# A change to a kernel

A Trainium2 kernel in raw Bass. Each change is traced through the code before it is run; then its result is given, and at the end why.

## The inputs

The reference program's inputs, by name, type and shape:

~~~text
L0_attn_x: float32 [2, 1024, 512]
L0_attn_Wqkv: float32 [512, 384]
L0_attn_bqkv: float32 [384]
L0_attn_Wo: float32 [128, 512]
L0_attn_bo: float32 [512]
L0_ffn_gate_qweight: int32 [64, 1376]
L0_ffn_gate_scales: float32 [4, 1376]
L0_ffn_gate_qzeros: int32 [4, 172]
L0_ffn_gate_g_idx: int32 [512]
L0_ffn_up_qweight: int32 [64, 1376]
L0_ffn_up_scales: float32 [4, 1376]
L0_ffn_up_qzeros: int32 [4, 172]
L0_ffn_up_g_idx: int32 [512]
L0_ffn_down_qweight: int32 [172, 512]
L0_ffn_down_scales: float32 [10, 512]
L0_ffn_down_qzeros: int32 [10, 64]
L0_ffn_down_g_idx: int32 [1376]
~~~

## The kernel

This version passes the check below. Parts that the changes do not touch are left out, as marked.

~~~python
from contextlib import ExitStack
import numpy as np
import concourse.bass as bass
from concourse import mybir
F32 = mybir.dt.float32
F32R = mybir.dt.float32r
BF16 = mybir.dt.bfloat16
I32 = mybir.dt.int32
ALU = mybir.AluOpType
ACT = mybir.ActivationFunctionType
AX_X = mybir.AxisListType.X
P = 128
TOKENS, HID, INTER = 2048, 512, 1376
PACK, BITS, GROUP = 8, 4, 128
ROWS = 512
ROUNDS = TOKENS // ROWS
RT = ROWS // P
KT = HID // P
NT = -(-INTER // P)
GK, GD = HID // GROUP, INTER // GROUP
HEAD = HID // 4
SEQ = 1024
QT = SEQ // P
EPS = 1e-5
SCALE = float(np.float32(1.0) / np.sqrt(np.float32(HEAD)))
PASSES = ((0, 0), (0, 1), (1, 0))
UNITS = 3 * NT
QSLOTS = 6
ITEM_QKV = UNITS
ITEM_O = UNITS + KT
ITEM_FFN = (0, UNITS + KT + 1)
Z_ROW = 32
def width(i):
    return min(P, INTER - i * P)
def macaron(nc, x, w_qkv, b_qkv, w_o, b_o, packed, scales, zeros, g_idx, ident, shifts, groups, out):
    ctx = ExitStack()
    with ctx:
        at = [-(-nc.sbuf_base // 64) * 64]
        def place(name, shape, dtype, offset=None):
            size = int(np.prod(shape[1:])) * (2 if dtype == BF16 else 4)
            t = nc.alloc_sbuf_tensor_at(name, shape, dtype, offset=at[0] if offset is None else offset)
            if offset is None:
                at[0] += -(-size // 32) * 32
            return t
        wgu_at = at[0]
        wgu = place("wgu", [P, NT, 2, 2, KT, P], F32R)
        wd_at = at[0]
# ... lines 48 to 54 left out
        qs = place("qs", [P, QSLOTS, KT, P], I32)
        wf = place("wf", [P, 2, KT * P], F32)
        wi = place("wi", [P, KT * P], BF16)
        tab = [place("tab_gate", [P, INTER], BF16), place("tab_up", [P, INTER], BF16), place("tab_down", [P, HID], BF16)]
        oh_gu = place("oh_gu", [P, 2, HID], BF16)
        oh_d = place("oh_d", [P, INTER], BF16)
        idt = place("idt", [P, P], F32)
        shift = place("shift", [P, 1], I32)
        grp = place("grp", [P, 2], F32)
        bqkv = place("bqkv", [P, 3], F32)
        stats = place("stats", [P, RT, 6], F32)
        mv = place("mv", [P, RT, 2], F32)
        rstd = place("rstd", [P, RT], F32)
        mhalf = place("mhalf", [P, RT], F32)
        spare = place("spare", [P, 1], F32)
        assert at[0] <= nc.sbuf_usable_end, at[0]
        tmp_at = wd_at + 5 * 2 * HID * 4
        idx = place("idx", [P, 2 * HID + INTER], I32, tmp_at)
        idf = place("idf", [P, 2 * HID + INTER], F32, tmp_at + 9600)
        cut = [wd_at + 2 * 2 * HID * 4]
        def scratch(name, shape, dtype):
            t = place(name, shape, dtype, cut[0])
            cut[0] += -(-int(np.prod(shape[1:])) * (2 if dtype == BF16 else 4) // 32) * 32
            return t
        SC = GK * INTER // P
        ZP = 16
        ZC = GK * INTER // PACK // ZP
        SP_D, SC_D = 8 * GD, HID // 8
        ZP_D, ZC_D = 4 * GD, HID // PACK // 4
        cuts = []
# ... lines 85 to 90 left out
                scratch(f"zq_{kind}", [P, z_c], I32)[0:z_p, :],
                scratch(f"zi_{kind}", [P, z_c, PACK], I32)[0:z_p, :, :],
                scratch(f"zb_{kind}", [P, z_c, PACK], BF16)[0:z_p, :, :]))
        assert cut[0] <= tmp_at
        wq = place("wq", [P, 2, KT, 3 * HEAD], F32R, qs_at)
        over = [wgu_at + 3 * 2 * 2 * KT * P * 4]
        def place_over(name, shape, dtype):
            t = place(name, shape, dtype, over[0])
            over[0] += int(np.prod(shape[1:])) * 4
            return t
# ... lines 101 to 117 left out
        def x_rows(t):
            return xn_odd if isinstance(t, int) and t in (5, 7) else xn
        def x_turned(t):
            return xT_odd if isinstance(t, int) and t in (5, 7) else xT
        XN_LOADS = {6: 5, 7: 2, 8: 6}
        ps = ctx.enter_context(nc.psum_tensor("ps", [P, 8, 512], F32))
        TURN_BANK = (2, 3, 0, 1)
        Z_BANK, S_BANK, DOWN_BANK = 2, 3, 4
        def turn_bank(t, k):
            return 4 + k if isinstance(t, int) and t == 0 else TURN_BANK[k]
        PT_BANK, PV_BANK, OUT_BANK, VT_BANK = 2, 0, 1, 3
        V_BANK, Q_BANK, K_BANK = 4, 5, 6
        stream = nc.dram_tensor("stream", [2 * TOKENS, HID], F32, kind="Internal").ap()
        def sem(name):
            return ctx.enter_context(nc.semaphore(name))
        d_small, d_scr, d_zr, d_idx, d_xn, d_xn_odd, d_wo, d_bo = (
            sem(n) for n in ("d_small", "d_scr", "d_zr", "d_idx", "d_xn", "d_xn_odd", "d_wo", "d_bo"))
        d_q = [sem(f"d_q{n}") for n in range(QSLOTS)]
        d_tab = [sem(f"d_tab{n}") for n in range(3)]
        d_wf = [sem(f"d_wf{n}") for n in range(2)]
        d_x0 = [sem(f"d_x0{n}") for n in range(RT)]
        d_res = [sem(f"d_res{n}") for n in range(RT)]
# ... lines 140 to 145 left out
        s_h, s_hlo, s_xlo, s_sum, s_bn, s_var, s_ln, s_int, s_unp, s_wf, s_tab, s_oh = (
            sem(n) for n in ("s_h", "s_hlo", "s_xlo", "s_sum", "s_bn", "s_var", "s_ln", "s_int", "s_unp", "s_wf", "s_tab", "s_oh"))
        s_qkvlo, s_max, s_nmx, s_plo, s_olo, s_rinv, s_last = (
            sem(n) for n in ("s_qkvlo", "s_max", "s_nmx", "s_plo", "s_olo", "s_rinv", "s_last"))
        s_cst, s_rstd, s_wlo, s_xb, s_att = (sem(n) for n in ("s_cst", "s_rstd", "s_wlo", "s_xb", "s_att"))
        def by_dve(b, j):
            return b == 1 and j >= QT - 2
        def out_bank(b, j):
            return DOWN_BANK + j % 2 if by_dve(b, j) else OUT_BANK
        def f32(ap):
            return ap.bitcast(F32)
        def unit(u):
            return u % 3, u // 3
# ... lines 159 to 163 left out
        def unit_weights(u, half):
            m, i = unit(u)
            if m == 2:
                return wd[0:width(i), i, half, :]
            return wgu[:, i, half, m, :, 0:width(i)]
# ... lines 169 to 174 left out
        dst_of = (stream[0:TOKENS, :], out)
        def row_tiles(dram, first):
            return dram[bass.ds(first, ROWS), :].rearrange("(r p) c -> p r c", p=P)
        block = ctx.enter_context(nc.Block())
        @block.sync
        def _(sp):
            def load_round(dram, first, t):
                odd = x_rows(t) is xn_odd
                sp.wait_ge(s_turn, KT * (t - (1 if odd or t in (6, 8) else 0)) if isinstance(t, int) else KT * t)
                sp.dma_start(x_rows(t)[:, :, :], row_tiles(dram, first)).then_inc(d_xn_odd if odd else d_xn, 16)
            def load_residual(dram, first, t, slots=range(RT)):
                for r in slots:
# ... lines 187 to 189 left out
            def load_units(phase, units):
                for u in units:
                    n = UNITS * phase + u
                    m, i = unit(u)
                    s = n % QSLOTS
                    if u >= QSLOTS:
                        sp.wait_ge(s_int, n - QSLOTS + 1)
                    kt = range(1) if m == 2 else range(KT)
                    for k in kt:
                        if m == 2:
                            rows = packed[2][i * 16:i * 16 + width(i) // PACK, :]
                            dst = unit_view(u, qs[:, s, :, :].rearrange("p k c -> p (k c)"))
                        else:
                            rows = packed[m][k * 16:(k + 1) * 16, i * P:i * P + width(i)]
                            dst = qs[:, s, k, 0:width(i)]
                        n_rows, n_cols = rows.shape
                        src = rows.rearrange("r (o c) -> r o c", o=1).to_broadcast([n_rows, PACK, n_cols])
                        sp.dma_start(dst, src).then_inc(d_q[s], 16)
            def store_round(dram, first, f):
                for r in range(RT):
                    row = first + r * P
                    count = RT * f + r + 1
                    if not isinstance(count, int):
                        count = sp.to_reg(count)
                        sp.wait_ge(s_tab, 5)
                    sp.wait_ge(s_sum, count)
                    sp.dma_start(dram[bass.ds(row, P), :], xres[:, r, :]).then_inc(d_st[r], 16)
            def flat(ap, n_cols):
                return ap.rearrange("g n -> (g n)").rearrange("(p c) -> p c", c=n_cols)
            (sc_gu, _, _, parts_gu, zq_gu, _, zb_gu), (sc_d, _, _, parts_d, zq_d, _, zb_d) = cuts
            for m in range(2):
                sp.dma_start(sc_gu[:, m * SC:(m + 1) * SC], flat(scales[m], SC)).then_inc(d_scr, 16)
            for m in range(2):
                sp.dma_start(zq_gu[m * ZP:(m + 1) * ZP, :], flat(zeros[m], ZC)).then_inc(d_zr, 16)
            sp.dma_start(idt[:, :], ident).then_inc(d_small, 16)
            load_units(0, [0])
            def table(m, parts, zb_rows, g):
                for j in range(3):
                    sp.dma_start(tab[m][j * g:(j + 1) * g, :], parts[:, j, :]).then_inc(d_tab[m], 16)
                sp.dma_start(tab[m][Z_ROW:Z_ROW + g, :], zb_rows.rearrange("p c j -> p (c j)")).then_inc(d_tab[m], 16)
            sp.wait_ge(s_tab, 14)
            for m in range(2):
                table(m, parts_gu[:, :, m * SC:(m + 1) * SC], zb_gu[m * ZP:(m + 1) * ZP, :, :], GK)
            load_units(0, [1])
            sp.dma_start(sc_d, flat(scales[2], SC_D)).then_inc(d_scr, 16)
            sp.dma_start(zq_d, flat(zeros[2], ZC_D)).then_inc(d_zr, 16)
            load_units(0, [2])
            sp.wait_ge(s_tab, 28)
            table(2, parts_d, zb_d, GD)
            load_units(0, [3])
            def ffn(phase):
                src, dst = (x, stream[TOKENS:2 * TOKENS, :])[phase], (stream[0:TOKENS, :], out)[phase]
                t0, f0 = 8 * phase, 4 * phase
                load_round(src, ROWS, t0 + 1)
                if phase == 0:
                    for r in range(RT):
                        sp.dma_start(xres[:, r, :], src[r * P:(r + 1) * P, :]).then_inc(d_res[r], 16)
                    load_units(0, range(4, UNITS))
                else:
                    load_residual(src, 0, t0)
                    load_units(1, range(QSLOTS, UNITS))
                store_round(dst, 0, f0)
                with sp.Fori(0, ROUNDS - 2) as before:
                    c = before + 1
                    load_round(src, ROWS * (c + 1), t0 + c + 1)
                    load_residual(src, ROWS * c, t0 + c)
                    store_round(dst, ROWS * c, f0 + c)
                c = ROUNDS - 1
                if phase == 0:
                    load_round(stream, 0, t0 + ROUNDS)
                load_residual(src, ROWS * c, t0 + c)
                if phase == 0:
                    for k in range(KT):
                        item = ITEM_QKV + k
                        sp.wait_ge(s_wlo, item - 1)
                        sp.dma_start(wf[:, item % 2, 0:3 * HEAD], w_qkv[k * P:(k + 1) * P, :]).then_inc(d_wf[item % 2], 16)
                    sp.wait_ge(s_up, NT * c + 4)
                    load_round(stream, ROWS, 5)
                    sp.wait_ge(s_up, NT * c + 6)
                    sp.wait_ge(s_wlo, ITEM_O - 1)
                    sp.dma_start(wf[:, ITEM_O % 2, :], w_o).then_inc(d_wo, 16)
                    sp.dma_start(bo[:, :], b_o.rearrange("(o n) -> o n", o=1).to_broadcast([P, HID])).then_inc(d_bo, 16)
                store_round(dst, ROWS * c, f0 + c)
# ... lines 273 to 304 left out
        def _(pe):
            def product(bank_ap, lhs, rhs, first, last):
                for n, (a, b) in enumerate(PASSES):
                    mm = pe.matmul(bank_ap, lhs(a), rhs(b), start=first and n == 0, stop=last and n == 2)
                return mm
            def turn(t, kts):
                for k in kts:
                    for r in range(RT):
                        mm = pe.transpose(ps[:, turn_bank(t, k), r * P:(r + 1) * P], x_rows(t)[:, r, k * P:(k + 1) * P],
                                          idt[:, :])
                    mm.then_inc(s_turn, 1)
            def gate_up(i, m, pair, kts=range(KT)):
                w = width(i)
                for k in kts:
                    mm = product(ps[0:w, 2 * pair + m, :], lambda h: wgu[:, i, h, m, k, 0:w], lambda h: xT[:, h, k, :],
                                 k == 0, k == KT - 1)
                if k == KT - 1:
                    mm.then_inc((s_gate, s_up)[m], 1)
            def down(i, n):
                w = width(i)
# ... lines 325 to 329 left out
            def scales_zeros(phase, u):
                if u >= UNITS:
                    return
                m, i = unit(u)
                w = width(i)
                if u:
                    if phase == 0 and u == 2:
                        pe.wait_ge(s_oh, 8)
                        pe.wait_ge(d_tab[2], 64)
                    pe.wait_ge(s_wf, UNITS * phase + u)
                g = (GK, GK, GD)[m]
                for rows, bank in ((slice(Z_ROW, Z_ROW + g), Z_BANK), (slice(0, 3 * g), S_BANK)):
                    if m == 2:
                        mm = pe.matmul(ps[0:w, bank, :], oh_d[rows, i * P:i * P + w], tab[2][rows, :], start=True, stop=True)
                    else:
                        for k in range(KT):
                            mm = pe.matmul(ps[:, bank, k * P:k * P + w], oh_gu[rows, m, k * P:(k + 1) * P],
                                           tab[m][rows, i * P:i * P + w], start=True, stop=True)
                mm.then_inc(s_sz, 1)
            def ffn_round(phase, c, dequant, turn_next):
                f, t, item = 4 * phase + c, 8 * phase + c, ITEM_FFN[phase]
                pe.wait_ge(s_xlo, KT * (t + 1))
                if dequant and phase == 0:
                    pe.wait_ge(d_tab[1], 64)
                    scales_zeros(phase, 1)
                for i in range(NT):
                    n = NT * f + i
                    pair = 0 if dequant else i % 2
                    if dequant:
                        pe.wait_ge(s_wlo, item + 3 * i + 1)
                        if i:
                            pe.wait_ge(s_h, n)
                    elif i >= 2:
                        pe.wait_ge(s_h, n - 1)
                    if dequant and i == 0:
                        for m in range(2):
                            if m:
                                pe.wait_ge(s_wlo, item + 2)
                            for half in range(2):
                                gate_up(0, m, pair, (2 * half, 2 * half + 1))
                                scales_zeros(phase, 2 + 2 * m + half)
                        continue
                    gate_up(i, 0, pair)
                    if dequant:
                        scales_zeros(phase, 3 * i + 3)
                        pe.wait_ge(s_wlo, item + 3 * i + 2)
                    gate_up(i, 1, pair)
                    if dequant:
                        scales_zeros(phase, 3 * i + 4)
                    if i == 0:
                        continue
                    if i == NT - 1:
                        break
                    if i == 1:
                        if not dequant:
                            pe.wait_ge(s_sum, RT * f)
                        elif phase:
                            pe.wait_ge(s_last, 2)
                    if dequant:
                        pe.wait_ge(s_wlo, item + 3 * (i - 1) + 3)
                    down(i - 1, n - 1)
                    if dequant:
                        scales_zeros(phase, 3 * i + 5)
                n = NT * f + NT - 1
                if turn_next:
                    pe.wait_ge(s_ln, RT * (t + 2))
                    if dequant:
                        pe.wait_ge(s_wf, UNITS * (phase + 1))
                    else:
                        pe.wait_ge(s_h, n)
                    turn(t + 1, (0, 1))
                if dequant:
                    pe.wait_ge(s_wlo, item + UNITS)
                down(NT - 2, n - 1)
                if turn_next:
                    pe.wait_ge(s_h, n + 1)
                    turn(t + 1, (2, 3))
                down(NT - 1, n)
# ... lines 408 to 471 left out
            def project(b, j):
                g = j // 2
                pe.wait_ge(s_olo, 4 * b + g + 1)
                if j and not by_dve(b, j):
                    pe.wait_ge(s_out, QT * b + j)
                product(ps[:, out_bank(b, j), :], lambda h: oT[:, g % 2, h, (j % 2) * P:(j % 2 + 1) * P],
                        lambda h: wo[:, h, :], True, True).then_inc(s_proj, 1)
            pe.wait_ge(d_small, 64)
            pe.wait_ge(s_ln, RT)
            turn(0, range(KT))
            pe.wait_ge(d_tab[0], 64)
            pe.wait_ge(s_oh, 4)
            scales_zeros(0, 0)
            ffn_round(0, 0, True, True)
            with pe.Fori(1, ROUNDS) as c:
                ffn_round(0, c, False, True)
# ... lines 488 to 527 left out
        def _(act):
            def x_hi(t, kts=range(KT)):
                for k in kts:
                    act.wait_ge(s_turn, KT * t + k + 1)
                    act.activation(x_turned(t)[:, 0, k, :], ps[:, turn_bank(t, k), :], ACT.Copy).then_inc(s_xhi, 1)
# ... lines 533 to 538 left out
            def ffn_round(phase, c, dequant, turn_next, last_of_first=False):
                f, t = 4 * phase + c, 8 * phase + c
                if dequant and phase == 0:
                    w_hi(phase, 0)
                    w_hi(phase, 1)
                for i in range(NT):
                    n = NT * f + i
                    w = width(i)
                    pair = 0 if dequant else i % 2
                    act.wait_ge(s_gate, n + 1)
                    if not dequant or phase or i >= 2:
                        act.wait_ge(s_hlo, n - 1)
                    act.activation(hs[0:w, i % 2, :], ps[0:w, 2 * pair, :], ACT.Silu).then_inc(s_silu, 1)
                    if dequant:
                        for u in (2, 3) if i == 0 else (3 * i + 3,):
                            w_hi(phase, u)
                    act.wait_ge(s_h, n + 1)
                    if not dequant or phase or i >= 2:
                        act.wait_ge(s_down, n - 1)
                    act.activation(hT[0:w, i % 2, 0, :], hs[0:w, i % 2, :], ACT.Copy).then_inc(s_hhi, 1)
                    if dequant:
                        w_hi(phase, 3 * i + 4)
                        w_hi(phase, 3 * i + 5)
                    if last_of_first and 1 <= i <= KT:
                        slot = (ITEM_QKV + i - 1) % 2
                        act.wait_ge(d_wf[slot], 16 * ((i + 1) // 2))
                        act.activation(wq[:, 0, i - 1, :], wf[:, slot, 0:3 * HEAD], ACT.Copy).then_inc(s_whi, 1)
                if turn_next:
                    x_hi(t + 1)
            for r in range(RT):
                act.dma_start(xn[:, r, :], x[r * P:(r + 1) * P, :]).then_inc(d_x0[r], 16)
            n_idx = Z_ROW + GD
            for m, cols in enumerate((slice(0, HID), slice(HID, 2 * HID), slice(2 * HID, 2 * HID + INTER))):
                n = cols.stop - cols.start
                act.dma_start(idx[0:n_idx, cols], g_idx[m].rearrange("(o n) -> o n", o=1).to_broadcast([n_idx, n]))\
                   .then_inc(d_idx, 16)
            act.dma_start(grp[:, :], groups).then_inc(d_small, 16)
            act.dma_start(shift[:, :], shifts).then_inc(d_small, 16)
            act.dma_start(bqkv[:, :], b_qkv.rearrange("(j p) -> p j", p=P), allow_slow_non_contiguous=True).then_inc(d_small, 16)
            x_hi(0)
            ffn_round(0, 0, True, True)
            with act.Fori(1, ROUNDS - 1) as c:
                ffn_round(0, c, False, True)
            ffn_round(0, ROUNDS - 1, False, True, last_of_first=True)
            act.wait_ge(d_wo, 16)
            act.activation(wo[:, 0, :], wf[:, ITEM_O % 2, :], ACT.Copy).then_inc(s_whi, 1)
            def p_hi(b, j):
                m, g = QT * b + j, j // 2
                for half in range(2):
                    act.wait_ge(s_pturn, 2 * m + half + 1)
                    if g >= 2 and j % 2 == 0 and half == 0:
                        act.wait_ge(s_pv, 4 * b + g - 1)
                    act.activation(pT[:, g % 2, 0, 4 * half:4 * half + 4, (j % 2) * P:(j % 2 + 1) * P],
                                   ps[:, PT_BANK + half, :].rearrange("p (k c) -> p k c", k=4), ACT.Copy).then_inc(s_phi, 1)
# ... lines 593 to 606 left out
            def v_bias(a):
                act.wait_ge(s_qkv, 3 * a + 1)
                act.activation(vt[:, :], ps[:, V_BANK, :], ACT.Identity, bias=bqkv[:, 2:3]).then_inc(s_qkvhi, 1)
# ... lines 610 to 658 left out
        def _(dve):
            def ln_stats(t, tiles, n_load=None):
                if n_load is not None:
                    dve.wait_ge(d_xn_odd if x_rows(t) is xn_odd else d_xn, 16 * n_load)
                for r in tiles:
                    if isinstance(t, int) and t == 0:
                        dve.wait_ge(d_x0[r], 16)
                    dve.bn_stats(stats[:, r, :], x_rows(t)[:, r, :]).then_inc(s_bn, 1)
            def ln_var(t):
                dve.wait_ge(s_bn, RT * (t + 1))
                dve.memset(spare[:, :], 0.0)
                for r in range(RT):
                    aggr = dve.bn_aggr(mv[:, r, :], stats[:, r, :])
                aggr.then_inc(s_var, 1)
                dve.wait_ge(s_var, 2 * t + 1)
                dve.tensor_scalar(rstd[:, :], mv[:, :, 1], EPS, None, ALU.add).then_inc(s_var, 1)
            def ln_apply(t, tiles):
                dve.wait_ge(s_rstd, t + 1)
                for r in tiles:
                    dve.tensor_scalar(x_rows(t)[:, r, :], x_rows(t)[:, r, :], mv[:, r, 0:1], rstd[:, r:r + 1],
                                      ALU.subtract, ALU.mult).then_inc(s_ln, 1)
            def x_lo(t, kts=range(KT)):
                dst = x_turned(t)
                for k in kts:
                    dve.wait_ge(s_xhi, KT * t + k + 1)
                    dve.tensor_tensor(out=dst[:, 1, k, :], in0=ps[:, turn_bank(t, k), :], in1=f32(dst[:, 0, k, :]),
                                      op=ALU.subtract).then_inc(s_xlo, 1)
            def unpack(phase, u):
                if u >= UNITS:
                    return
                n = UNITS * phase + u
                s = n % QSLOTS
                dve.wait_ge(d_q[s], q_ready[n])
                flat = unit_view(u, qs[:, s, :, :].rearrange("p k c -> p (k c)"))
                dve.tensor_scalar(flat, flat, shift[0:flat.shape[0], 0:1], 15, ALU.logical_shift_right,
                                  ALU.bitwise_and).then_inc(s_unp, 1)
            def dequantise(phase, u):
                if u >= UNITS:
                    return
                n, item = UNITS * phase + u, ITEM_FFN[phase] + u
                flat = unit_view(u, qs[:, n % QSLOTS, :, :].rearrange("p k c -> p (k c)"))
                dve.wait_ge(s_unp, n + 1)
                dve.wait_ge(s_sz, n + 1)
                dve.tensor_tensor(out=unit_view(u, wi[:, :]), in0=flat, in1=unit_view(u, ps[:, Z_BANK, :]),
                                  op=ALU.subtract).then_inc(s_int, 1)
                dve.wait_ge(s_int, n + 1)
                if item >= 2:
                    dve.wait_ge(s_wlo, item - 1)
                dve.tensor_tensor(out=unit_view(u, wf[:, item % 2, :]), in0=unit_view(u, wi[:, :]),
                                  in1=unit_view(u, ps[:, S_BANK, :]), op=ALU.mult).then_inc(s_wf, 1)
                unpack(phase, u + 1)
            def ffn_round(phase, c, dequant, turn_next, last_of_first=False):
                f, t = 4 * phase + c, 8 * phase + c
                if dequant and phase == 0:
                    dequantise(phase, 1)
                    dve.wait_ge(d_scr, 48)
                    cut_scales(*cuts[1])
                    dve.wait_ge(d_zr, 48)
                    unpack_zeros(*cuts[1])
                    one_hot_down()
                for i in range(NT):
                    n = NT * f + i
                    w = width(i)
                    pair = 0 if dequant else i % 2
                    if dequant:
                        for u in (2, 3, 4) if i == 0 else (3 * i + 3,):
                            dequantise(phase, u)
                    dve.wait_ge(s_up, n + 1)
                    dve.wait_ge(s_silu, n + 1)
                    dve.tensor_tensor(out=hs[0:w, i % 2, :], in0=hs[0:w, i % 2, :], in1=ps[0:w, 2 * pair + 1, :],
                                      op=ALU.mult).then_inc(s_h, 1)
                    if dequant and i:
                        dequantise(phase, 3 * i + 4)
                    if turn_next:
                        if i in (2, 3):
                            ln_stats(t + 1, (2 * i - 4, 2 * i - 3), (c + 1 if phase == 0 else c + 7) if i == 2 else None)
                        if i == 4:
                            ln_var(t + 1)
                        if i in (5, 6):
                            ln_apply(t + 1, (2 * i - 10, 2 * i - 9))
                    if last_of_first:
                        if i in (7, 8):
                            ln_stats(5, (2 * i - 14, 2 * i - 13), 1 if i == 7 else None)
                        if i == 9:
                            ln_var(5)
                        if i == 10:
                            ln_apply(5, range(RT))
                    dve.wait_ge(s_hhi, n + 1)
                    dve.tensor_tensor(out=hT[0:w, i % 2, 1, :], in0=hs[0:w, i % 2, :], in1=f32(hT[0:w, i % 2, 0, :]),
                                      op=ALU.subtract).then_inc(s_hlo, 1)
                    if dequant:
                        dequantise(phase, 3 * i + 5)
                if turn_next:
                    x_lo(t + 1)
                dve.wait_ge(s_down, NT * (f + 1))
                for r in range(RT):
                    dve.wait_ge(d_res[r], 16 * (t + 1))
                    dve.scalar_tensor_tensor(out=xres[:, r, :], in0=ps[:, DOWN_BANK + r, :], scalar=0.5, in1=xres[:, r, :],
                                             op0=ALU.mult, op1=ALU.add).then_inc(s_sum, 1)
            made = [0]
            def step(*instructions):
                for make in instructions:
                    make().then_inc(s_tab, 1)
                    made[0] += 1
                dve.wait_ge(s_tab, made[0])
            def cut_scales(sc, rest, rest2, parts, zq, zi, zb):
                step(lambda: dve.tensor_copy(parts[:, 0, :], sc))
                step(lambda: dve.tensor_tensor(out=rest, in0=sc, in1=parts[:, 0, :], op=ALU.subtract))
                step(lambda: dve.tensor_copy(parts[:, 1, :], rest))
                step(lambda: dve.tensor_tensor(out=rest2, in0=rest, in1=parts[:, 1, :], op=ALU.subtract))
                step(lambda: dve.tensor_copy(parts[:, 2, :], rest2))
            def unpack_zeros(sc, rest, rest2, parts, zq, zi, zb):
                step(*(lambda j=j: dve.tensor_scalar(zi[:, :, j], zq, BITS * j, 15, ALU.logical_shift_right, ALU.bitwise_and)
                       for j in range(PACK)))
                step(lambda: dve.tensor_scalar(zb.rearrange("p c j -> p (c j)"), zi.rearrange("p c j -> p (c j)"),
                                               1.0, None, ALU.add))
            dve.wait_ge(d_scr, 32)
            cut_scales(*cuts[0])
            dve.wait_ge(d_zr, 32)
            unpack_zeros(*cuts[0])
            ln_stats(0, range(RT))
            ln_var(0)
            dve.wait_ge(d_small, 64)
            rows = Z_ROW + GD
            done = [0]
            def one_hot(cols, n_groups, which, dst):
                src, tmp = idx[0:rows, cols], idf[0:rows, cols]
                g = float(n_groups)
                for make in (
                    lambda: dve.tensor_scalar(tmp, src, 0.0, g, ALU.is_lt, ALU.mult),
                    lambda: dve.tensor_tensor(out=tmp, in0=tmp, in1=src, op=ALU.add),
                    lambda: dve.tensor_scalar(tmp, tmp, g - 1.0, 0.0, ALU.min, ALU.max),
                    lambda: dve.tensor_scalar(dst, tmp, grp[0:rows, which:which + 1], None, ALU.is_equal),
                ):
                    make().then_inc(s_oh, 1)
                    done[0] += 1
                    dve.wait_ge(s_oh, done[0])
            def one_hot_down():
                one_hot(slice(2 * HID, 2 * HID + INTER), GD, 1, oh_d[0:rows, :])
            ln_apply(0, range(RT))
            dve.wait_ge(d_idx, 48)
            one_hot(slice(0, 2 * HID), GK, 0, oh_gu[0:rows, :, :].rearrange("p m n -> p (m n)"))
            unpack(0, 0)
            dequantise(0, 0)
            x_lo(0)
# ... lines 804 to 886 left out
        def _(pool):
            def deviation(t):
                pool.wait_ge(s_var, 2 * (t + 1))
                pool.tensor_tensor(out=rstd[:, :], in0=rstd[:, :], in1=mhalf[:, :], op=ALU.pow).then_inc(s_rstd, 1)
            def w_lo(phase, u):
                if u >= UNITS:
                    return
                item = ITEM_FFN[phase] + u
                pool.wait_ge(s_whi, item + 1)
                pool.tensor_tensor(out=unit_weights(u, 1), in0=unit_view(u, wf[:, item % 2, :]),
                                   in1=f32(unit_weights(u, 0)), op=ALU.subtract).then_inc(s_wlo, 1)
            pool.memset(mhalf[:, :], -0.5).then_inc(s_cst, 1)
            pool.wait_ge(s_cst, 1)
            deviation(0)
            def ffn(phase):
                for u in range(UNITS):
                    if u == 16:
                        deviation(8 * phase + 1)
                    w_lo(phase, u)
                with pool.Fori(1, ROUNDS - 1) as c:
                    deviation(8 * phase + 1 + c)
# ... lines 908 to 938 left out
def kernel(**inputs):
# ... lines 940 to 943 left out
    def take(name, a):
        a = np.ascontiguousarray(a)
        arrays[name] = a
        return nc.dram_tensor(name, a.shape, mybir.dt.from_np(a.dtype), kind="ExternalInput").ap()
    src = {k: take(f"in_{k}", np.asarray(v)) for k, v in inputs.items()}
    ident = take("in_ident", np.eye(P, dtype=np.float32))
    shifts = take("in_shifts", (BITS * (np.arange(P) % PACK)).astype(np.int32)[:, None])
    rows = np.arange(P)
    groups = take("in_groups", np.stack([rows % GK, np.where(rows < Z_ROW, rows % GD, rows - Z_ROW)], 1).astype(np.float32))
    out = nc.dram_tensor("out_0", (TOKENS, HID), F32, kind="ExternalOutput").ap()
    mats = ("gate", "up", "down")
    macaron(nc, src["L0_attn_x"].rearrange("b s c -> (b s) c"), src["L0_attn_Wqkv"], src["L0_attn_bqkv"],
# ... lines 956 to 961 left out
~~~

## The check

Each version is built for the chip and then run in the instruction-level simulator with its race detector on. The run must end, and the outputs must be finite and agree with the reference within bounds. A version can fail by a data race, a semaphore race, a deadlock, NaN or inf, wrong values, a read of memory that it has not written, or a refusal by the build. The simulator fills memory that was never written with NaN and refuses most reads of bytes that still belong to an earlier tile.

## Change 1, to the kernel above

~~~diff
--- before.py
+++ after.py
@@ -30,6 +30,10 @@
 ITEM_O = UNITS + KT
 ITEM_FFN = (0, UNITS + KT + 1)
 Z_ROW = 32
+FOLD = 64
+D_TILES = 6
+D_COLS = D_TILES * P
+D_FROM = INTER - D_COLS
 def width(i):
     return min(P, INTER - i * P)
 def macaron(nc, x, w_qkv, b_qkv, w_o, b_o, packed, scales, zeros, g_idx, ident, shifts, groups, out):
@@ -55,12 +59,13 @@
         qs = place("qs", [P, QSLOTS, KT, P], I32)
         wf = place("wf", [P, 2, KT * P], F32)
         wi = place("wi", [P, KT * P], BF16)
-        tab = [place("tab_gate", [P, INTER], BF16), place("tab_up", [P, INTER], BF16), place("tab_down", [P, HID], BF16)]
-        oh_gu = place("oh_gu", [P, 2, HID], BF16)
-        oh_d = place("oh_d", [P, INTER], BF16)
+        tab_gu = place("tab_gu", [P, INTER], BF16)
+        tab_d = place("tab_d", [P, HID], BF16)
+        oh_gu = place("oh_gu", [P, HID], BF16)
+        oh_d = place("oh_d", [P, D_COLS], BF16)
         idt = place("idt", [P, P], F32)
         shift = place("shift", [P, 1], I32)
-        grp = place("grp", [P, 2], F32)
+        grp = place("grp", [P, 4], F32)
         bqkv = place("bqkv", [P, 3], F32)
         stats = place("stats", [P, RT, 6], F32)
         mv = place("mv", [P, RT, 2], F32)
@@ -69,12 +74,12 @@
         spare = place("spare", [P, 1], F32)
         assert at[0] <= nc.sbuf_usable_end, at[0]
         tmp_at = wd_at + 5 * 2 * HID * 4
-        idx = place("idx", [P, 2 * HID + INTER], I32, tmp_at)
-        idf = place("idf", [P, 2 * HID + INTER], F32, tmp_at + 9600)
-        cut = [wd_at + 2 * 2 * HID * 4]
+        idx = place("idx", [P, HID + D_COLS], I32, tmp_at)
+        idf = place("idf", [P, HID + D_COLS], F32, tmp_at + (HID + D_COLS) * 4)
+        free = [wd_at + 2 * 2 * HID * 4]
         def scratch(name, shape, dtype):
-            t = place(name, shape, dtype, cut[0])
-            cut[0] += -(-int(np.prod(shape[1:])) * (2 if dtype == BF16 else 4) // 32) * 32
+            t = place(name, shape, dtype, free[0])
+            free[0] += -(-int(np.prod(shape[1:])) * (2 if dtype == BF16 else 4) // 32) * 32
             return t
         SC = GK * INTER // P
         ZP = 16
@@ -91,7 +96,7 @@
                 scratch(f"zq_{kind}", [P, z_c], I32)[0:z_p, :],
                 scratch(f"zi_{kind}", [P, z_c, PACK], I32)[0:z_p, :, :],
                 scratch(f"zb_{kind}", [P, z_c, PACK], BF16)[0:z_p, :, :]))
-        assert cut[0] <= tmp_at
+        assert free[0] <= tmp_at
         wq = place("wq", [P, 2, KT, 3 * HEAD], F32R, qs_at)
         over = [wgu_at + 3 * 2 * 2 * KT * P * 4]
         def place_over(name, shape, dtype):
@@ -130,10 +135,10 @@
         stream = nc.dram_tensor("stream", [2 * TOKENS, HID], F32, kind="Internal").ap()
         def sem(name):
             return ctx.enter_context(nc.semaphore(name))
-        d_small, d_scr, d_zr, d_idx, d_xn, d_xn_odd, d_wo, d_bo = (
-            sem(n) for n in ("d_small", "d_scr", "d_zr", "d_idx", "d_xn", "d_xn_odd", "d_wo", "d_bo"))
+        d_small, d_cut_gu, d_cut_d, d_idx_gu, d_idx_d, d_xn, d_xn_odd, d_bqkv, d_wo, d_bo = (
+            sem(n) for n in ("d_small", "d_cut_gu", "d_cut_d", "d_idx_gu", "d_idx_d", "d_xn", "d_xn_odd", "d_bqkv", "d_wo", "d_bo"))
         d_q = [sem(f"d_q{n}") for n in range(QSLOTS)]
-        d_tab = [sem(f"d_tab{n}") for n in range(3)]
+        d_tab = [sem(f"d_tab{n}") for n in range(4)]
         d_wf = [sem(f"d_wf{n}") for n in range(2)]
         d_x0 = [sem(f"d_x0{n}") for n in range(RT)]
         d_res = [sem(f"d_res{n}") for n in range(RT)]
@@ -147,7 +152,8 @@
             sem(n) for n in ("s_h", "s_hlo", "s_xlo", "s_sum", "s_bn", "s_var", "s_ln", "s_int", "s_unp", "s_wf", "s_tab", "s_oh"))
         s_qkvlo, s_max, s_nmx, s_plo, s_olo, s_rinv, s_last = (
             sem(n) for n in ("s_qkvlo", "s_max", "s_nmx", "s_plo", "s_olo", "s_rinv", "s_last"))
-        s_cst, s_rstd, s_wlo, s_xb, s_att = (sem(n) for n in ("s_cst", "s_rstd", "s_wlo", "s_xb", "s_att"))
+        s_cst, s_cut, s_ohd, s_rstd, s_wlo, s_xb, s_att = (
+            sem(n) for n in ("s_cst", "s_cut", "s_ohd", "s_rstd", "s_wlo", "s_xb", "s_att"))
         def by_dve(b, j):
             return b == 1 and j >= QT - 2
         def out_bank(b, j):
@@ -175,6 +181,45 @@
         dst_of = (stream[0:TOKENS, :], out)
         def row_tiles(dram, first):
             return dram[bass.ds(first, ROWS), :].rearrange("(r p) c -> p r c", p=P)
+        def flat(ap, n_cols):
+            return ap.rearrange("g n -> (g n)").rearrange("(p c) -> p c", c=n_cols)
+        def table(eng, m, at_row=0):
+            if m == 2:
+                (_, _, _, parts, _, _, zb), dst, g, done = cuts[1], tab_d, GD, d_tab[3 if at_row else 2]
+            else:
+                (_, _, _, parts, _, _, zb), dst, g, done, at_row = cuts[0], tab_gu, GK, d_tab[m], FOLD * m
+                parts, zb = parts[:, :, m * SC:(m + 1) * SC], zb[m * ZP:(m + 1) * ZP, :, :]
+            for j in range(3):
+                eng.dma_start(dst[at_row + j * g:at_row + (j + 1) * g, :], parts[:, j, :]).then_inc(done, 16)
+            row = at_row + Z_ROW
+            eng.dma_start(dst[row:row + g, :], zb.rearrange("p c j -> p (c j)")).then_inc(done, 16)
+        def maker(eng, semaphore):
+            made = [0]
+            def step(*instructions):
+                for make in instructions:
+                    make().then_inc(semaphore, 1)
+                    made[0] += 1
+                eng.wait_ge(semaphore, made[0])
+            return step
+        CUT_STEPS, ZERO_STEPS = 5, PACK + 1
+        def cut_scales(eng, step, sc, rest, rest2, parts, zq, zi, zb):
+            step(lambda: eng.tensor_copy(parts[:, 0, :], sc))
+            step(lambda: eng.tensor_tensor(out=rest, in0=sc, in1=parts[:, 0, :], op=ALU.subtract))
+            step(lambda: eng.tensor_copy(parts[:, 1, :], rest))
+            step(lambda: eng.tensor_tensor(out=rest2, in0=rest, in1=parts[:, 1, :], op=ALU.subtract))
+            step(lambda: eng.tensor_copy(parts[:, 2, :], rest2))
+        def unpack_zeros(eng, step, sc, rest, rest2, parts, zq, zi, zb):
+            step(*(lambda j=j: eng.tensor_scalar(zi[:, :, j], zq, BITS * j, 15, ALU.logical_shift_right, ALU.bitwise_and)
+                   for j in range(PACK)))
+            step(lambda: eng.tensor_scalar(zb.rearrange("p c j -> p (c j)"), zi.rearrange("p c j -> p (c j)"),
+                                           1.0, None, ALU.add))
+        def clamp_and_compare(eng, step, cols, n_groups, which, dst):
+            step(lambda: eng.tensor_scalar(idf[:, cols], idx[:, cols], -float(n_groups), n_groups - 1.0, ALU.max, ALU.min))
+            step(lambda: eng.tensor_scalar(dst, idf[:, cols], grp[:, which + 2:which + 3], None, ALU.is_equal))
+        def one_hot(eng, step, cols, which, dst):
+            step(lambda: eng.scalar_tensor_tensor(out=dst, in0=idf[:, cols], scalar=grp[:, which:which + 1], in1=dst,
+                                                  op0=ALU.is_equal, op1=ALU.add))
+        GU_COLS, DOWN_COLS = slice(0, HID), slice(HID, HID + D_COLS)
         block = ctx.enter_context(nc.Block())
         @block.sync
         def _(sp):
@@ -214,29 +259,25 @@
                         sp.wait_ge(s_tab, 5)
                     sp.wait_ge(s_sum, count)
                     sp.dma_start(dram[bass.ds(row, P), :], xres[:, r, :]).then_inc(d_st[r], 16)
-            def flat(ap, n_cols):
-                return ap.rearrange("g n -> (g n)").rearrange("(p c) -> p c", c=n_cols)
             (sc_gu, _, _, parts_gu, zq_gu, _, zb_gu), (sc_d, _, _, parts_d, zq_d, _, zb_d) = cuts
             for m in range(2):
-                sp.dma_start(sc_gu[:, m * SC:(m + 1) * SC], flat(scales[m], SC)).then_inc(d_scr, 16)
+                sp.dma_start(sc_gu[:, m * SC:(m + 1) * SC], flat(scales[m], SC)).then_inc(d_cut_gu, 16)
             for m in range(2):
-                sp.dma_start(zq_gu[m * ZP:(m + 1) * ZP, :], flat(zeros[m], ZC)).then_inc(d_zr, 16)
+                sp.dma_start(zq_gu[m * ZP:(m + 1) * ZP, :], flat(zeros[m], ZC)).then_inc(d_cut_gu, 16)
+            sp.dma_start(sc_d, flat(scales[2], SC_D)).then_inc(d_cut_d, 16)
+            sp.dma_start(zq_d, flat(zeros[2], ZC_D)).then_inc(d_cut_d, 16)
+            sp.dma_start(grp[:, :], groups).then_inc(d_small, 16)
+            sp.dma_start(shift[:, :], shifts).then_inc(d_small, 16)
             sp.dma_start(idt[:, :], ident).then_inc(d_small, 16)
             load_units(0, [0])
-            def table(m, parts, zb_rows, g):
-                for j in range(3):
-                    sp.dma_start(tab[m][j * g:(j + 1) * g, :], parts[:, j, :]).then_inc(d_tab[m], 16)
-                sp.dma_start(tab[m][Z_ROW:Z_ROW + g, :], zb_rows.rearrange("p c j -> p (c j)")).then_inc(d_tab[m], 16)
-            sp.wait_ge(s_tab, 14)
-            for m in range(2):
-                table(m, parts_gu[:, :, m * SC:(m + 1) * SC], zb_gu[m * ZP:(m + 1) * ZP, :, :], GK)
-            load_units(0, [1])
-            sp.dma_start(sc_d, flat(scales[2], SC_D)).then_inc(d_scr, 16)
-            sp.dma_start(zq_d, flat(zeros[2], ZC_D)).then_inc(d_zr, 16)
-            load_units(0, [2])
-            sp.wait_ge(s_tab, 28)
-            table(2, parts_d, zb_d, GD)
+            sp.wait_ge(s_tab, CUT_STEPS + ZERO_STEPS)
+            table(sp, 1)
+            load_units(0, [1, 2])
+            sp.wait_ge(s_cut, CUT_STEPS)
+            sp.wait_ge(s_tab, CUT_STEPS + 2 * ZERO_STEPS)
+            table(sp, 2)
             load_units(0, [3])
+            table(sp, 2, FOLD)
             def ffn(phase):
                 src, dst = (x, stream[TOKENS:2 * TOKENS, :])[phase], (stream[0:TOKENS, :], out)[phase]
                 t0, f0 = 8 * phase, 4 * phase
@@ -313,9 +354,11 @@
                         mm = pe.transpose(ps[:, turn_bank(t, k), r * P:(r + 1) * P], x_rows(t)[:, r, k * P:(k + 1) * P],
                                           idt[:, :])
                     mm.then_inc(s_turn, 1)
-            def gate_up(i, m, pair, kts=range(KT)):
+            def gate_up(i, m, pair, kts=range(KT), by_tile=False):
                 w = width(i)
                 for k in kts:
+                    if by_tile:
+                        pe.wait_ge(s_xlo, k + 1)
                     mm = product(ps[0:w, 2 * pair + m, :], lambda h: wgu[:, i, h, m, k, 0:w], lambda h: xT[:, h, k, :],
                                  k == 0, k == KT - 1)
                 if k == KT - 1:
@@ -333,25 +376,29 @@
                 m, i = unit(u)
                 w = width(i)
                 if u:
-                    if phase == 0 and u == 2:
-                        pe.wait_ge(s_oh, 8)
-                        pe.wait_ge(d_tab[2], 64)
+                    if phase == 0 and u in (2, 3 * D_TILES + 2):
+                        if u == 2:
+                            pe.wait_ge(s_oh, 4)
+                        pe.wait_ge(d_tab[2 if u == 2 else 3], 64)
                     pe.wait_ge(s_wf, UNITS * phase + u)
                 g = (GK, GK, GD)[m]
-                for rows, bank in ((slice(Z_ROW, Z_ROW + g), Z_BANK), (slice(0, 3 * g), S_BANK)):
+                row = FOLD if m == 1 or (m == 2 and i >= D_TILES) else 0
+                for rows, bank in ((slice(row + Z_ROW, row + Z_ROW + g), Z_BANK), (slice(row, row + 3 * g), S_BANK)):
                     if m == 2:
-                        mm = pe.matmul(ps[0:w, bank, :], oh_d[rows, i * P:i * P + w], tab[2][rows, :], start=True, stop=True)
+                        col = i * P - (D_FROM if row else 0)
+                        mm = pe.matmul(ps[0:w, bank, :], oh_d[rows, col:col + w], tab_d[rows, :], start=True, stop=True)
                     else:
                         for k in range(KT):
-                            mm = pe.matmul(ps[:, bank, k * P:k * P + w], oh_gu[rows, m, k * P:(k + 1) * P],
-                                           tab[m][rows, i * P:i * P + w], start=True, stop=True)
+                            mm = pe.matmul(ps[:, bank, k * P:k * P + w], oh_gu[rows, k * P:(k + 1) * P],
+                                           tab_gu[rows, i * P:i * P + w], start=True, stop=True)
                 mm.then_inc(s_sz, 1)
             def ffn_round(phase, c, dequant, turn_next):
                 f, t, item = 4 * phase + c, 8 * phase + c, ITEM_FFN[phase]
-                pe.wait_ge(s_xlo, KT * (t + 1))
                 if dequant and phase == 0:
                     pe.wait_ge(d_tab[1], 64)
                     scales_zeros(phase, 1)
+                else:
+                    pe.wait_ge(s_xlo, KT * (t + 1))
                 for i in range(NT):
                     n = NT * f + i
                     pair = 0 if dequant else i % 2
@@ -366,7 +413,7 @@
                             if m:
                                 pe.wait_ge(s_wlo, item + 2)
                             for half in range(2):
-                                gate_up(0, m, pair, (2 * half, 2 * half + 1))
+                                gate_up(0, m, pair, (2 * half, 2 * half + 1), by_tile=phase == 0 and m == 0)
                                 scales_zeros(phase, 2 + 2 * m + half)
                         continue
                     gate_up(i, 0, pair)
@@ -476,12 +523,12 @@
                     pe.wait_ge(s_out, QT * b + j)
                 product(ps[:, out_bank(b, j), :], lambda h: oT[:, g % 2, h, (j % 2) * P:(j % 2 + 1) * P],
                         lambda h: wo[:, h, :], True, True).then_inc(s_proj, 1)
-            pe.wait_ge(d_small, 64)
+            pe.wait_ge(d_tab[0], 64)
+            pe.wait_ge(s_oh, 3)
+            scales_zeros(0, 0)
+            pe.wait_ge(d_small, 48)
             pe.wait_ge(s_ln, RT)
             turn(0, range(KT))
-            pe.wait_ge(d_tab[0], 64)
-            pe.wait_ge(s_oh, 4)
-            scales_zeros(0, 0)
             ffn_round(0, 0, True, True)
             with pe.Fori(1, ROUNDS) as c:
                 ffn_round(0, c, False, True)
@@ -567,19 +614,21 @@
                     x_hi(t + 1)
             for r in range(RT):
                 act.dma_start(xn[:, r, :], x[r * P:(r + 1) * P, :]).then_inc(d_x0[r], 16)
-            n_idx = Z_ROW + GD
-            for m, cols in enumerate((slice(0, HID), slice(HID, 2 * HID), slice(2 * HID, 2 * HID + INTER))):
-                n = cols.stop - cols.start
-                act.dma_start(idx[0:n_idx, cols], g_idx[m].rearrange("(o n) -> o n", o=1).to_broadcast([n_idx, n]))\
-                   .then_inc(d_idx, 16)
-            act.dma_start(grp[:, :], groups).then_inc(d_small, 16)
-            act.dma_start(shift[:, :], shifts).then_inc(d_small, 16)
-            act.dma_start(bqkv[:, :], b_qkv.rearrange("(j p) -> p j", p=P), allow_slow_non_contiguous=True).then_inc(d_small, 16)
+            for m, dst, n, src, d_idx in (
+                    (0, idx[0:FOLD, 0:HID], HID, g_idx[0], d_idx_gu),
+                    (1, idx[FOLD:P, 0:HID], HID, g_idx[1], d_idx_gu),
+                    (2, idx[0:FOLD, HID:HID + D_COLS], D_COLS, g_idx[2][0:D_COLS], d_idx_d),
+                    (2, idx[FOLD:P, HID:HID + D_COLS], D_COLS, g_idx[2][D_FROM:INTER], d_idx_d)):
+                act.dma_start(dst, src.rearrange("(o n) -> o n", o=1).to_broadcast([FOLD, n])).then_inc(d_idx, 16)
+            act.wait_ge(s_tab, CUT_STEPS + ZERO_STEPS)
+            table(act, 0)
+            act.dma_start(bqkv[:, :], b_qkv.rearrange("(j p) -> p j", p=P), allow_slow_non_contiguous=True).then_inc(d_bqkv, 16)
             x_hi(0)
             ffn_round(0, 0, True, True)
             with act.Fori(1, ROUNDS - 1) as c:
                 ffn_round(0, c, False, True)
             ffn_round(0, ROUNDS - 1, False, True, last_of_first=True)
+            act.wait_ge(d_bqkv, 16)
             act.wait_ge(d_wo, 16)
             act.activation(wo[:, 0, :], wf[:, ITEM_O % 2, :], ACT.Copy).then_inc(s_whi, 1)
             def p_hi(b, j):
@@ -711,11 +760,8 @@
                 f, t = 4 * phase + c, 8 * phase + c
                 if dequant and phase == 0:
                     dequantise(phase, 1)
-                    dve.wait_ge(d_scr, 48)
-                    cut_scales(*cuts[1])
-                    dve.wait_ge(d_zr, 48)
-                    unpack_zeros(*cuts[1])
-                    one_hot_down()
+                    dve.wait_ge(s_ohd, 2)
+                    one_hot(dve, compare, DOWN_COLS, 1, oh_d[:, :])
                 for i in range(NT):
                     n = NT * f + i
                     w = width(i)
@@ -755,49 +801,20 @@
                     dve.wait_ge(d_res[r], 16 * (t + 1))
                     dve.scalar_tensor_tensor(out=xres[:, r, :], in0=ps[:, DOWN_BANK + r, :], scalar=0.5, in1=xres[:, r, :],
                                              op0=ALU.mult, op1=ALU.add).then_inc(s_sum, 1)
-            made = [0]
-            def step(*instructions):
-                for make in instructions:
-                    make().then_inc(s_tab, 1)
-                    made[0] += 1
-                dve.wait_ge(s_tab, made[0])
-            def cut_scales(sc, rest, rest2, parts, zq, zi, zb):
-                step(lambda: dve.tensor_copy(parts[:, 0, :], sc))
-                step(lambda: dve.tensor_tensor(out=rest, in0=sc, in1=parts[:, 0, :], op=ALU.subtract))
-                step(lambda: dve.tensor_copy(parts[:, 1, :], rest))
-                step(lambda: dve.tensor_tensor(out=rest2, in0=rest, in1=parts[:, 1, :], op=ALU.subtract))
-                step(lambda: dve.tensor_copy(parts[:, 2, :], rest2))
-            def unpack_zeros(sc, rest, rest2, parts, zq, zi, zb):
-                step(*(lambda j=j: dve.tensor_scalar(zi[:, :, j], zq, BITS * j, 15, ALU.logical_shift_right, ALU.bitwise_and)
-                       for j in range(PACK)))
-                step(lambda: dve.tensor_scalar(zb.rearrange("p c j -> p (c j)"), zi.rearrange("p c j -> p (c j)"),
-                                               1.0, None, ALU.add))
-            dve.wait_ge(d_scr, 32)
-            cut_scales(*cuts[0])
-            dve.wait_ge(d_zr, 32)
-            unpack_zeros(*cuts[0])
+            dve.wait_ge(d_cut_gu, 64)
+            tables = maker(dve, s_tab)
+            cut_scales(dve, tables, *cuts[0])
+            unpack_zeros(dve, tables, *cuts[0])
             ln_stats(0, range(RT))
             ln_var(0)
-            dve.wait_ge(d_small, 64)
-            rows = Z_ROW + GD
-            done = [0]
-            def one_hot(cols, n_groups, which, dst):
-                src, tmp = idx[0:rows, cols], idf[0:rows, cols]
-                g = float(n_groups)
-                for make in (
-                    lambda: dve.tensor_scalar(tmp, src, 0.0, g, ALU.is_lt, ALU.mult),
-                    lambda: dve.tensor_tensor(out=tmp, in0=tmp, in1=src, op=ALU.add),
-                    lambda: dve.tensor_scalar(tmp, tmp, g - 1.0, 0.0, ALU.min, ALU.max),
-                    lambda: dve.tensor_scalar(dst, tmp, grp[0:rows, which:which + 1], None, ALU.is_equal),
-                ):
-                    make().then_inc(s_oh, 1)
-                    done[0] += 1
-                    dve.wait_ge(s_oh, done[0])
-            def one_hot_down():
-                one_hot(slice(2 * HID, 2 * HID + INTER), GD, 1, oh_d[0:rows, :])
+            dve.wait_ge(d_small, 48)
+            dve.wait_ge(d_idx_gu, 32)
+            compare = maker(dve, s_oh)
+            clamp_and_compare(dve, compare, GU_COLS, GK, 0, oh_gu[:, :])
+            one_hot(dve, compare, GU_COLS, 0, oh_gu[:, :])
+            dve.wait_ge(d_cut_d, 32)
+            unpack_zeros(dve, tables, *cuts[1])
             ln_apply(0, range(RT))
-            dve.wait_ge(d_idx, 48)
-            one_hot(slice(0, 2 * HID), GK, 0, oh_gu[0:rows, :, :].rearrange("p m n -> p (m n)"))
             unpack(0, 0)
             dequantise(0, 0)
             x_lo(0)
@@ -897,7 +914,12 @@
                                    in1=f32(unit_weights(u, 0)), op=ALU.subtract).then_inc(s_wlo, 1)
             pool.memset(mhalf[:, :], -0.5).then_inc(s_cst, 1)
             pool.wait_ge(s_cst, 1)
+            pool.wait_ge(d_cut_d, 32)
+            cut_scales(pool, maker(pool, s_cut), *cuts[1])
             deviation(0)
+            pool.wait_ge(d_small, 48)
+            pool.wait_ge(d_idx_d, 32)
+            clamp_and_compare(pool, maker(pool, s_ohd), DOWN_COLS, GD, 1, oh_d[:, :])
             def ffn(phase):
                 for u in range(UNITS):
                     if u == 16:
@@ -948,8 +970,9 @@
     src = {k: take(f"in_{k}", np.asarray(v)) for k, v in inputs.items()}
     ident = take("in_ident", np.eye(P, dtype=np.float32))
     shifts = take("in_shifts", (BITS * (np.arange(P) % PACK)).astype(np.int32)[:, None])
-    rows = np.arange(P)
-    groups = take("in_groups", np.stack([rows % GK, np.where(rows < Z_ROW, rows % GD, rows - Z_ROW)], 1).astype(np.float32))
+    rows = np.arange(P) % FOLD
+    group = np.stack([rows % GK, np.where(rows < Z_ROW, rows % GD, rows - Z_ROW)], 1)
+    groups = take("in_groups", np.concatenate([group, group - [GK, GD]], 1).astype(np.float32))
     out = nc.dram_tensor("out_0", (TOKENS, HID), F32, kind="ExternalOutput").ap()
     mats = ("gate", "up", "down")
     macaron(nc, src["L0_attn_x"].rearrange("b s c -> (b s) c"), src["L0_attn_Wqkv"], src["L0_attn_bqkv"],
~~~

### Trace

1. Hunks in order.
 - Constants: FOLD=64, D_TILES=6, D_COLS=768, D_FROM=608.
 - `tab` becomes `tab_gu` and `tab_d`; `oh_gu` and `oh_d` shrink; `grp` has 4 columns.
 - `idx`/`idf` shrink to 1280 columns; `cut` is renamed `free`.
 - New semaphores d_cut_gu, d_cut_d, d_idx_gu, d_idx_d, d_bqkv, d_tab[3], s_cut, s_ohd; d_scr, d_zr, d_idx go.
 - `table`, `maker`, `cut_scales`, `unpack_zeros`, `clamp_and_compare`, `one_hot` become shared helpers.
 - SP: loads reordered, tables 1, 2 and 2-at-FOLD. ACT: index loads, table 0, bqkv on d_bqkv.
 - PE: `by_tile`, new rows and columns in `scales_zeros`, new waits, unit 0 before turn 0.
 - DVE and Pool: the preparation is split between them.
 - Host `groups` gets four columns.

2. Space. The tables lose one [P,1376] BF16 buffer (2752 bytes), `oh_gu` loses 1024 bytes and `oh_d` 1216; `grp` stays in its 32-byte slot. It fits. idx and idf take 5120 bytes each from tmp_at, less than before.

3. Counts on s_tab. DVE alone increments it: cut_scales(cuts[0]) 5, unpack_zeros 9 (14), unpack_zeros(cuts[1]) 9 (23). SP and ACT wait 14, then SP 23, which equals CUT_STEPS + 2*ZERO_STEPS. s_cut reaches 5 on Pool, s_ohd 2 on Pool. s_oh: 2+1=3 before unit 0, then 4 from the down one_hot; PE waits 3 and 4. All reachable and exact.

4. DMA counts. d_cut_gu: 4 DMAs, wait 64. d_cut_d: 2, wait 32. d_small: grp, shift, idt, wait 48. d_idx_gu and d_idx_d: 2 each, wait 32. d_tab entries: 4 each, wait 64. Each wait asks for the full total, so no partial sum can meet it.

5. Deadlock? DVE goes through tables 0, LN stats and one-hot, then `dve.wait_ge(d_cut_d, 32)`, then ln_apply, which needs Pool's deviation(0). Pool needs d_cut_d and s_var 2, which ln_var(0) has already given. PE unit 0 needs d_tab[0] (ACT after s_tab 14) and s_oh 3. dequantise(0,0) gets s_sz 1 and gives s_wf 1, which PE's scales_zeros(0,1) needs before gate_up. x_lo(0) needs s_xhi from turn 0, issued before that. Unit 2 needs s_oh 4, hence s_ohd 2, which Pool gives before its w_lo loop; table 2 needs s_cut 5 and s_tab 23, both earlier. No cycle.

6. PE banks and operands. Unit 0 writes banks 2 and 3; turn 0 uses `4 + k`, so banks 4 to 7. gate_up i=0 uses banks 0 and 1. `by_tile` waits s_xlo k+1 before tile k for m=0; m=1 comes after all four. Row slices start at 0, 32, 64 and 96, legal starts, with 4, 12, 10 or 30 rows. Columns: i=6 gives 768-608=160; i=10 gives 672 with w=96, ending at 768. For i=5 the low half ends at 768. Both fit.

7. Values. The clamp to [-g, g-1] followed by equality with `group-g` or `group` reproduces the old wrap: idx=-3, g=10 equals 7-10. idx=-20 clamps to -10, group 0, as before. `rows % FOLD` repeats the pattern at 64. idx is loaded on rows 0:64 and 64:128, so every row that is read was written.

8. bqkv: ACT waits d_bqkv after the first FFN, before `v_bias`. Other uses sit in left-out functions and cannot be settled.

9. Scratch lifetimes. `free` starts at wd_at + 8192. wd row i is unit 3i+2's and occupies 4096 bytes per i, taking the two halves of HID words that `unit_weights` indexes. The gate/up set: sc, rest, rest2 352 each, parts 544, zq 192, zi 1376, zb 704, total 3872. The down set starts at 12064: sc, rest, rest2 256 each, so parts_d at 12832 to 13216; zq 64, zi 512, zb_d at 13792 to 14048. These use the shapes implied by SC=43, SC_D=64, ZC_D=16, the lines creating sc to parts being left out. wd slot 3, half 0 is 12288 to 14336: it holds both parts_d and zb_d. Slot 3 belongs to unit 11.

10. Who reads parts_d last? `table(sp, 2, FOLD)`, four DMAs on d_tab[3] issued after unit 3's load. Who waits on d_tab[3]? Only `pe.wait_ge(d_tab[2 if u == 2 else 3], 64)` with u == 20, reached at `scales_zeros(phase, 3*i + 5)` with i=5. Unit 11's high half is written by ACT at i=2, through `w_hi(phase, 3 * i + 5)`, into `wd[.., 3, 0, :]`, and Pool writes only half 1. Is anything ordering that ACT write after the d_tab[3] reads? Unit 11 needs s_wf 12, hence s_sz 12 and d_q, and none of those carries d_tab[3]. In the earlier kernel the single down table was awaited through `d_tab[2]` at u == 2, before any wd slot was written; that still covers table 2 at row 0 but not the second copy.

11. Does the SP queue close it? Units 4 and on are loaded behind those DMAs on the same queue and DVE waits on their d_q before unit 11. The Trainium skill's DMA page states that completion is not FIFO per issuing engine: a later DMA's full semaphore says nothing of an earlier one's other engines. SP itself never waits for d_tab[3]. So the read of parts_d on partitions 0 to 79 and of zb_d stays unordered with the ACT write over the same bytes.

12. Same test on the other buffers. parts_gu and zb_gu are read by tables 0 and 1, awaited by PE before units 0 and 1; slot 2 is unit 8's: closed. idf, in slots 5 to 7, is last read by DVE's down one_hot, ahead of dequantise(0,2): closed. Pool's rest_d work is behind s_cut, then d_tab[2]: closed.

13. Weighing. Counts, values, banks and progress hold. The open place is the d_tab[3] table DMAs against unit 11's write of wd slot 3. In time the DMA would very likely finish first, so values should stay right, but the race detector works on ordering; the remaining doubt is how it treats same-queue DMAs, and w_hi's unseen lines. The forecast is a data race.

Verdict before the run: it fails with a data race (chance of passing: 27 in 100).

### Result

The version passed the check.

## Why change 1 passed

A near version failed with a semaphore race:

~~~text
SemaphoreRace: PE (I-769) waits for semaphore $118 d_tab2 >= 64, which can be met by SP (I-133) (incremented it to 16), SP (I-134) (incremented it to 32), SP (I-135) (incremented it to 48), SP (I-136) (incremented it to 64) and also by SP (I-141) (incremented it to 80), SP (I-142) (incremented it to 96), SP (I-143) (incremented it to 112), SP (I-144) (incremented it to 128): on hardware the wait may pass after either.
~~~

From that version to this one:

~~~diff
--- before.py
+++ after.py
@@ -139,5 +139,5 @@
             sem(n) for n in ("d_small", "d_cut_gu", "d_cut_d", "d_idx_gu", "d_idx_d", "d_xn", "d_xn_odd", "d_bqkv", "d_wo", "d_bo"))
         d_q = [sem(f"d_q{n}") for n in range(QSLOTS)]
-        d_tab = [sem(f"d_tab{n}") for n in range(3)]
+        d_tab = [sem(f"d_tab{n}") for n in range(4)]
         d_wf = [sem(f"d_wf{n}") for n in range(2)]
         d_x0 = [sem(f"d_x0{n}") for n in range(RT)]
@@ -186,12 +186,12 @@
         def table(eng, m, at_row=0):
             if m == 2:
-                (_, _, _, parts, _, _, zb), dst, g = cuts[1], tab_d, GD
+                (_, _, _, parts, _, _, zb), dst, g, done = cuts[1], tab_d, GD, d_tab[3 if at_row else 2]
             else:
-                (_, _, _, parts, _, _, zb), dst, g, at_row = cuts[0], tab_gu, GK, FOLD * m
+                (_, _, _, parts, _, _, zb), dst, g, done, at_row = cuts[0], tab_gu, GK, d_tab[m], FOLD * m
                 parts, zb = parts[:, :, m * SC:(m + 1) * SC], zb[m * ZP:(m + 1) * ZP, :, :]
             for j in range(3):
-                eng.dma_start(dst[at_row + j * g:at_row + (j + 1) * g, :], parts[:, j, :]).then_inc(d_tab[m], 16)
+                eng.dma_start(dst[at_row + j * g:at_row + (j + 1) * g, :], parts[:, j, :]).then_inc(done, 16)
             row = at_row + Z_ROW
-            eng.dma_start(dst[row:row + g, :], zb.rearrange("p c j -> p (c j)")).then_inc(d_tab[m], 16)
+            eng.dma_start(dst[row:row + g, :], zb.rearrange("p c j -> p (c j)")).then_inc(done, 16)
         def maker(eng, semaphore):
             made = [0]
@@ -380,5 +380,5 @@
                         if u == 2:
                             pe.wait_ge(s_oh, 4)
-                        pe.wait_ge(d_tab[2], 64 if u == 2 else 128)
+                        pe.wait_ge(d_tab[2 if u == 2 else 3], 64)
                     pe.wait_ge(s_wf, UNITS * phase + u)
                 g = (GK, GK, GD)[m]
~~~

Two places could break.

The two copies of the down table are sent as two groups of four DMAs, 64 each. If both count on one semaphore, nothing stops the second group's increments from meeting the wait for the first. The message shows this: PE's `d_tab2 >= 64` can be met by I-133 to I-136 and also by I-141 to I-144. `done = ... d_tab[3 if at_row else 2]`, the fourth semaphore and `pe.wait_ge(d_tab[2 if u == 2 else 3], 64)` give each wait its own full total. The DMA page of the Trainium skill warns against sharing between DMAs in flight.

The second place is the reuse of parts_d and zb_d, read by `table(sp, 2, FOLD)`, by wd slot 3. Only their reads must finish first. Unit 4's loads follow on SP. DVE's `dve.wait_ge(d_q[s], q_ready[n])` for unit 4 precedes its third `s_h`, and ACT waits `act.wait_ge(s_h, n + 1)` before `w_hi(phase, 3 * i + 5)` at i=2. The skill page states that a later descriptor's completion on an engine's queue means earlier ones have finished reading. By its rule for k, the table copies use 10 engines and the loads all 16. That the detector reasons this way is likely; the run shows only that it raised nothing.

On a chip. No chip run of this version is shown, and a pass in the simulator leaves that open.

The trace in hindsight. Step 11 went wrong: "So the read of parts_d on partitions 0 to 79 and of zb_d stays unordered with the ACT write". It applied the rule that completion is not FIFO per issuing engine, which matters for engines the later DMA does not use. Here the hazard is on a read, and the same DMA page says earlier reads on that engine's queue are finished. The shapes show coverage: destinations of 10 rows against sources of 80 and 40 partitions give k = 10, while unit 4's copies of 16 rows into 128 partitions give k = 16.

Step 10's "none of those carries d_tab[3]" is true of the semaphore but false as a claim of no order, since d_q carries the reads. Step 4 did close the near version's fault, with four DMAs and 64 for each d_tab, but passed over it without naming the two down tables as the risk. Step 12 misplaced idf: it starts 5120 bytes after `tmp_at`, so it lies in slots 6 and 7, with idx in slots 5 and 6; its order still holds.

To carry over. When a DMA's source buffer is reused without a wait on that DMA, check whether a later DMA on the same queue, covering at least the same engines, is awaited first: that orders the earlier read. When one table is sent twice, give each awaited group its own semaphore, unless the later group's increments are ordered after the wait for the first or after the increments that wait counts.
